# A change to a kernel

A Trainium2 kernel in Tile. Each change is traced through the code before it is run; then its result is given, and at the end why.

## The inputs

From the reference program:

~~~python
kernel_name = 'mk_prb_d1_jaxref_r4_ea2a1b'
~~~

The reference program's inputs, by name, type and shape:

~~~text
L0_attn_u: float32 [1, 2048, 1024]
L0_attn_Lambda_ri: float32 [64, 2]
L0_attn_p_ri: float32 [64, 2]
L0_attn_q_ri: float32 [64, 2]
L0_attn_Vc_ri: float32 [64, 64, 2]
L0_attn_Ct_ri: float32 [1, 64, 2]
L0_attn_Bp: float32 [64, 1]
L0_attn_D: float32 [1]
L0_attn_log_step: float32 [1]
L0_ffn_gate_Wq: int32 [2752, 512]
L0_ffn_up_Wq: int32 [2752, 512]
L0_ffn_down_Wq: int32 [1024, 1376]
L0_ffn_gate_scale: float32 [2752, 16]
L0_ffn_gate_zero: float32 [2752, 16]
L0_ffn_up_scale: float32 [2752, 16]
L0_ffn_up_zero: float32 [2752, 16]
L0_ffn_down_scale: float32 [1024, 43]
L0_ffn_down_zero: float32 [1024, 43]
~~~

## The kernel

This version passes the check below.

~~~python
import numpy as np
import concourse.bass as bass
from concourse import mybir
F16 = mybir.dt.float16
F32 = mybir.dt.float32
I32 = mybir.dt.int32
AF = mybir.ActivationFunctionType
ALU = mybir.AluOpType
PSUM = bass.MemoryType.PSUM
DRAM = bass.MemoryType.DRAM
P = 128
T = 2048
H = 1024
INTER = 2752
NPAIR = 10
NJ = 21
N_GRAN = 2 * NJ + 1 + 2 * NPAIR + 2
G_MIX = 2 * NJ
G_WD = G_MIX + 1
S4_AT = 8
BEHIND = {4: 13, 8: (1, 1, 5)}
WD_AT = (4, 5, 6, 7, 12, 13, 14, 15, 16, 17)
XS_AT = range(10, 16)
XS_ORDER = (0, 1, 3, 4, 5, 7)
G_WP = G_WD + 2 * NPAIR
XS = 64.0
WS = 1024.0
HS = 4.0
KS = 64.0
EPS = 1e-5
OFF = np.array([64 * b + 2 * (31 - r) + n for b in range(2) for n in range(2) for r in range(32)])
PROD = {1: (0, 3), 2: (1, 1), 3: (6, 0), 4: (3, 6), 5: (2, 2), 6: (5, 5), 7: (4, 4)}
GROUPS = [(0, 4), (4, 7), (7, 10)]
class Engine:
    def __init__(self, tc, engine):
        self.tc, self.engine, self.pin, self.last = tc, engine, False, None
    def __getattr__(self, name):
        method = getattr(self.engine, name)
        def issue(*args, **kw):
            if not self.pin:
                return method(*args, **kw)
            if self.last is None:
                self.last = method(*args, **kw)
            else:
                with self.tc.issue_after(self.last.ins):
                    self.last = method(*args, **kw)
            return self.last
        return issue
def build(nc, tc, x, xp, raw_d, sz_d, par_d, vct_d, tab_d, csrow_d, out):
    from contextlib import ExitStack
    es = ExitStack()
    with es:
        pool = lambda name, **k: es.enter_context(tc.tile_pool(name=name, **k))
        dr = pool("dr", bufs=1, space=DRAM)
        cst = pool("cst", bufs=1)
        u8 = pool("u8", bufs=14)
        hp_ = pool("h", bufs=10)
        hfp = pool("hf", bufs=3)
        psp = pool("ps", bufs=8, space=PSUM)
        XSP = [[dr.tile([P, 2, 4, 512], F16, name=f"XSP{c}{f}") for f in range(4)] for c in range(2)]
        HSP = [dr.tile([7, P, NPAIR, 1024], F16, name=f"HSP{c}") for c in range(2)]
        HPL = [dr.tile([P, 2, 3, 512], F16, name=f"HPL{c}") for c in range(2)]
        WDN = dr.tile([7, P, NPAIR, 1024], F16, name="WDN")
        WPN = dr.tile([P, 2, 2048], F16, name="WPN")
        KP = dr.tile([2, 1280], F16, name="KP")
        def htile(name):
            return hp_.tile([P, 512], F32, tag="h", name=name)
        def bank(name):
            return psp.tile([P, 512], F32, tag="ps", name=name)
        V, A = Engine(tc, nc.vector), Engine(tc, nc.scalar)
        SP, G, PE = Engine(tc, nc.sync), nc.gpsimd, nc.tensor
        warm = cst.tile([P, 1], F32, name="warm")
        G.memset(warm, 0.0)
        A.activation(warm, warm, AF.Silu)
        mhalf = cst.tile([P, 1], F32, name="mhalf")
        G.memset(mhalf, -0.5)
        xf = {}
        def xtile(cp, f):
            if (cp, f) not in xf:
                xf[cp, f] = u8.tile([P, 2, 4, 512], F16, tag="u8", name=f"x{cp}_{f}")
            return xf[cp, f]
        def split(dst, src):
            A.copy(dst[:, 0], src)
            V.tensor_tensor(dst[:, 1], src, dst[:, 0], ALU.subtract)
        def to_xt(cp, f, s, src):
            SP.dma_start_transpose(
                xtile(cp, f).rearrange("p a b c -> p (a b) c")[:, :, s * P : (s + 1) * P],
                src.rearrange("p a b -> p (a b)"),
            )
        def piece(name):
            return hfp.tile([P, 2, 2, 512], F16, tag="hf", name=name)
        xin = {}
        def fetch(*ts):
            for t in ts:
                xin[t] = u8.tile([P, 2048], F32, tag="u8", name=f"n{t}")
                SP.dma_start(xin[t][:, 0:1024], xp[t * P : (t + 1) * P, :])
        rs, los = {}, {}
        def norm_stat(t):
            st = cst.tile([P, 2, 6], F32, tag="st", bufs=3, name=f"st{t}")
            for i in range(2):
                V.bn_stats(st[:, i, :], xin[t][:, 512 * i : 512 * i + 512])
            mv = cst.tile([P, 2], F32, tag="mv", bufs=3, name=f"mv{t}")
            V.bn_aggr(mv, st)
            r = rs[t] = cst.tile([P, 2], F32, tag="rs", bufs=3, name=f"rs{t}")
            G.tensor_scalar(r[:, 0:1], mv[:, 1:2], EPS, XS**-2, ALU.add, ALU.mult)
            G.tensor_tensor(r[:, 0:1], r[:, 0:1], mhalf, ALU.pow)
            G.tensor_scalar(r[:, 1:2], mv[:, 0:1], r[:, 0:1], -1.0, ALU.mult, ALU.mult)
        def halves(t):
            pc = xin[t][:, 1024:2048].bitcast(F16).rearrange("p (a b c) -> p a b c", a=2, b=2)
            return xin[t][:, 0:1024].rearrange("p (a b) -> p a b", a=2), pc
        def norm_hi(t):
            xv, pc = halves(t)
            A.activation(xv, xv, AF.Identity, bias=rs[t][:, 1:2], scale=rs[t][:, 0:1])
            A.copy(pc[:, :, 0], xv)
        def norm_lo(t):
            xv, pc = halves(t)
            los[t] = V.tensor_tensor(pc[:, :, 1], xv, pc[:, :, 0], ALU.subtract)
            cp, c, s = t // 8, t // 4 % 2, t % 4
            for i in range(2):
                to_xt(cp, (3, 1, 7, 0)[2 * c + i], s, pc[:, i])
        def norm(t):
            norm_stat(t)
            norm_hi(t)
            norm_lo(t)
        def combine(cp):
            def hl(f, half):
                return [xtile(cp, f)[:, i, 2 * half : 2 * half + 2, :] for i in range(2)]
            sub, add = ALU.subtract, ALU.add
            a = [None, None]
            def into(half, f0, sign, f1, dst):
                h0, l0 = hl(f0, half)
                if f1 is None:
                    V.tensor_tensor(dst, h0, a[half], sub)
                    V.tensor_tensor(dst, dst, l0, add)
                else:
                    h1, l1 = hl(f1, half)
                    V.tensor_tensor(dst, h0, h1, sub)
                    V.tensor_tensor(dst, dst, l0, add)
                    V.tensor_tensor(dst, dst, l1, sub)
            def less(half, f):
                for part in hl(f, half):
                    V.tensor_tensor(a[half], a[half], part, sub)
            def hi(half, f, src):
                A.copy(hl(f, half)[0], src)
            def lo(half, f, src):
                h, l = hl(f, half)
                los[cp, half, f] = V.tensor_tensor(l, src, h, sub)
            for half in range(2):
                a[half] = (piece(f"ta{cp}{half}").rearrange("p a b c -> p (a b c)").bitcast(F32)
                           .rearrange("p (a b) -> p a b", a=2))
                into(half, 7, sub, 3, a[half])
                hi(half, 2, a[half])
                yield
            for half in range(2):
                lo(half, 2, a[half])
                into(half, 0, sub, None, a[half])
                hi(half, 5, a[half])
                yield
            c = [xtile(cp, 4).rearrange("p a b c -> p a (b c)").bitcast(F32)[:, :, 512 * half : 512 * half + 512]
                 for half in range(2)]
            for half in range(2):
                lo(half, 5, a[half])
                into(half, 1, sub, None, c[half])
                hi(half, 6, c[half])
                yield
            for half in range(2):
                less(half, 3)
                lo(half, 6, c[half])
                hi(half, 4, a[half])
                yield
            for half in range(2):
                lo(half, 4, a[half])
        ea = ExitStack()
        with ea:
            poola = lambda name, **k: ea.enter_context(tc.tile_pool(name=name, **k))
            wfp = poola("wf", bufs=4)
            natp = poola("nat", bufs=2)
            dqp = poola("dq", bufs=2)
            rawt = {}
            def load_raw(gi):
                raw = dqp.tile([P, 16, 32], I32, tag="raw", name=f"raw{gi}")
                ld = SP if gi < 4 or gi == G_MIX else G
                ld.dma_start(raw, raw_d[gi].rearrange("p (a b) -> p a b", a=16))
                sz = dqp.tile([P, 2, 16], F32, tag="sz", bufs=4, name=f"sz{gi}")
                ld.dma_start(sz, sz_d[gi])
                return raw, sz
            def unpack(gi):
                raw, sz = load_raw(gi) if gi not in rawt else rawt.pop(gi)
                w = dqp.tile([P, 7, 256], F32, tag="w", bufs=2, name=f"w{gi}")
                wv = w.rearrange("p a b -> p (a b)")[:, 0:1024]
                q = wv.bitcast(I32).rearrange("p (a b c) -> p a b c", a=16, b=2)
                V.tensor_scalar(q[:, :, 0, :], raw, 4, 15, ALU.logical_shift_right, ALU.bitwise_and)
                V.tensor_scalar(q[:, :, 1, :], raw, 15, None, ALU.bitwise_and)
                return w, sz
            def scale_v(w, sz):
                w3 = w.rearrange("p a b -> p (a b)")[:, 0:1024].rearrange("p (a b) -> p a b", a=16)
                bc = lambda k: sz[:, k].unsqueeze(2).to_broadcast([P, 16, 64])
                V.tensor_tensor(w3, w3.bitcast(I32), bc(1), ALU.subtract)
                V.scalar_tensor_tensor(w3, w3, WS, bc(0), ALU.mult, ALU.mult)
            def scale_a(gi, w, sz):
                wv = w.rearrange("p a b -> p (a b)")
                sc = dqp.tile([P, 2, 16], F32, tag="sc", name=f"sc{gi}")
                G.tensor_scalar(sc[:, 0], sz[:, 0], WS, None, ALU.mult)
                G.tensor_tensor(sz[:, 1], sz[:, 1], sc[:, 0], ALU.mult)
                G.tensor_scalar(sc[:, 1], sz[:, 1], -1.0, None, ALU.mult)
                for g in range(16):
                    A.activation(
                        wv[:, 64 * g : 64 * g + 64], wv[:, 64 * g : 64 * g + 64].bitcast(I32), AF.Identity,
                        bias=sc[:, 1, g : g + 1], scale=sc[:, 0, g : g + 1],
                    )
            def dequant(gi, on_act=True):
                w, sz = unpack(gi)
                if on_act:
                    scale_a(gi, w, sz)
                else:
                    scale_v(w, sz)
                return w
            def factors(gi, w, b_side):
                op = ALU.subtract if b_side else ALU.add
                V.tensor_tensor(w[:, 4], w[:, 0], w[:, 2], ALU.subtract)
                V.tensor_tensor(w[:, 2], w[:, 2], w[:, 3], op)
                if b_side:
                    V.tensor_tensor(w[:, 5], w[:, 0], w[:, 2], ALU.subtract)
                else:
                    V.tensor_tensor(w[:, 5], w[:, 2], w[:, 0], ALU.subtract)
                V.tensor_tensor(w[:, 6], w[:, 1], w[:, 5], ALU.subtract)
                nat = natp.tile([P, 7, 2, 256], F16, tag="nat", name=f"nat{gi}")
                split(nat.rearrange("p f a b -> p a f b"), w)
                return nat
            def plain_hi(gi, w):
                nat = natp.tile([P, 2, 1024], F16, tag="nat", name=f"natp{gi}")
                A.copy(nat[:, 0], w.rearrange("p a b -> p (a b)")[:, :1024])
                return nat
            def plain_lo(nat, w):
                V.tensor_tensor(nat[:, 1], w.rearrange("p a b -> p (a b)")[:, :1024], nat[:, 0], ALU.subtract)
            def plain_t(gi, nat):
                wf = wtile(gi)
                last[0] = SP.dma_start_transpose(wf[:, 0:16, :], nat.rearrange("p a b -> p (a b)"))
                return wf
            def mix_t(nat):
                for i in range(2):
                    SP.dma_start_transpose(wtile(i)[:, 16:24, :], nat[:, i])
            wft = {}
            def wtile(gi):
                if gi not in wft:
                    wft[gi] = wfp.tile([P, 28, P], F16, tag="wf", name=f"wf{gi}")
                return wft[gi]
            last = [None]
            def keep_x(cp, f):
                with tc.issue_after(last[0].ins):
                    SP.dma_start(XSP[cp][f], xf[cp, (3, 1, 7, 0)[f]])
            def load_w(j):
                r = []
                for gi in (2 * j, 2 * j + 1):
                    if gi in BEHIND:
                        with tc.issue_after(los[BEHIND[gi]].ins):
                            w, sz = unpack(gi)
                        scale_a(gi, w, sz)
                    else:
                        w = dequant(gi)
                    nat = factors(gi, w, False)
                    wf = wtile(gi)
                    last[0] = SP.dma_start_transpose(wf, nat.rearrange("p a b c -> p (a b c)"))
                    r.append(wf)
                return r
            def load_wd(p):
                for kq in range(2):
                    gi = G_WD + 2 * p + kq
                    nat = factors(gi, dequant(gi), True)
                    SP.dma_start(
                        WDN[:, :, p, 512 * kq : 512 * kq + 512].rearrange("f p c -> p f c"),
                        nat.rearrange("p f a b -> p f (a b)"),
                    )
            def load_wp(i):
                gi = G_WP + i
                w = dequant(gi)
                nat = plain_hi(gi, w)
                plain_lo(nat, w)
                SP.dma_start(WPN[:, i, :], nat.rearrange("p a b -> p (a b)"))
            PASS = ((0, 0), (0, 1), (1, 0))
            def plain(ps, w, cp, c, ts=slice(0, 512)):
                xt = [xtile(cp, f) for f in ((3, 1), (7, 0))[c]]
                for k in range(8):
                    for n, (wi, xi) in enumerate(PASS):
                        PE.matmul(ps[:, ts], w(k, wi), xt[k // 4][:, xi, k % 4, ts],
                                  start=(k == 0 and n == 0), stop=(k == 7 and n == 2))
            def mix(cp, c):
                ps = bank(f"mix{cp}{c}")
                plain(ps, lambda k, wi: wtile(wi)[:, 16 + k, :], cp, c)
                return ps
            def mix_h(cp, c, ps):
                hi = slice(64, 128)
                sa = htile(f"msa{cp}{c}")
                A.activation(sa[hi], ps[0:64], AF.Silu, scale=1.0 / (XS * WS))
                V.scalar_tensor_tensor(sa[hi], ps[hi], HS / (XS * WS), sa[hi], ALU.mult, ALU.mult)
                pc = htile(f"mpc{cp}{c}").bitcast(F16).rearrange("p (a b) -> p a b", a=2)
                A.copy(pc[hi, 0], sa[hi])
                V.tensor_tensor(pc[hi, 1], sa[hi], pc[hi, 0], ALU.subtract)
                SP.dma_start(HPL[cp][0:64, c, 2, :], pc[hi, 0])
                SP.dma_start(HPL[cp][64:128, c, 2, :], pc[hi, 1])
            slots = {}
            def gate_up(j, cp, wf):
                def prod(i, ps, start, stop):
                    fa, fb = PROD[i]
                    xt = xtile(cp, fb)
                    for kt in range(4):
                        for n, (wi, xi) in enumerate(PASS):
                            PE.matmul(
                                ps, wf[kt // 2][:, 4 * fa + 2 * wi + kt % 2, :], xt[:, xi, kt, :],
                                start=(start and kt == 0 and n == 0), stop=(stop and kt == 3 and n == 2),
                                skip_group_check=not start,
                            )
                nm = f"{j}_{cp}"
                isc = 1.0 / (XS * WS)
                bA, bB = bank("A" + nm), bank("B" + nm)
                prod(1, bA, True, True)
                u2 = htile("u2_" + nm)
                A.copy(u2, bA)
                prod(6, bB, True, True)
                V.tensor_tensor(u2, bB, u2, ALU.add)
                prod(2, bA, False, True)
                sa = htile("sa_" + nm)
                A.activation(sa, bA, AF.Silu, scale=isc)
                bC = bank("C" + nm)
                prod(7, bC, True, True)
                u3 = htile("u3_" + nm)
                V.tensor_tensor(u3, bC, u2, ALU.add)
                bD = bank("D" + nm)
                prod(5, bD, True, True)
                hb = htile("hb_" + nm)
                V.tensor_tensor(hb, bD, u3, ALU.add)
                prod(4, bC, False, True)
                ha = htile("ha_" + nm)
                V.tensor_tensor(ha, bC, u2, ALU.add)
                V.scalar_tensor_tensor(ha, ha, HS * isc, sa, ALU.mult, ALU.mult)
                prod(3, bD, False, True)
                V.tensor_tensor(u2, bD, u2, ALU.add)
                A.activation(u2, u2, AF.Silu, scale=isc)
                V.scalar_tensor_tensor(hb, hb, HS * isc, u2, ALU.mult, ALU.mult)
                finish_h(j, cp, ha, hb)
            def gate_up_plain(j, cp, c, wf, by_tile=False):
                nm = f"{j}_{cp}{c}"
                isc = 1.0 / (XS * WS)
                bg, bu = bank("g" + nm), bank("u" + nm)
                for ts in [slice(s * P, s * P + P) for s in range(4)] if by_tile else [slice(0, 512)]:
                    for m, ps in ((0, bg), (1, bu)):
                        plain(ps, lambda k, wi: wf[k % 4 // 2][:, 8 * wi + 4 * m + k // 4 * 2 + k % 2, :], cp, c, ts)
                h = htile("h_" + nm)
                A.activation(h, bg, AF.Silu, scale=isc)
                V.scalar_tensor_tensor(h, bu, HS * isc, h, ALU.mult, ALU.mult)
                return h
            def finish_h(j, cp, ha, hb):
                nm = f"{j}_{cp}"
                if j == NJ - 1:
                    pc = piece("hpl" + nm)
                    split(pc[:, 0], ha)
                    split(pc[:, 1], hb)
                    SP.dma_start(HPL[cp][:, :, 0:2, :], pc)
                    return
                if j % 2 == 0:
                    slots[cp] = (ha, hb)
                    return
                s0, s2 = slots.pop(cp)
                s1, s3 = ha, hb
                pr = j // 2
                def emit(f0, srcs):
                    pc = piece(f"hf{nm}_{f0}")
                    for i, s in enumerate(srcs):
                        split(pc[:, i], s)
                    n = len(srcs)
                    SP.dma_start(
                        HSP[cp][f0 : f0 + n, :, pr, :].rearrange("f p c -> p f c"),
                        pc[:, :n].rearrange("p f a b -> p f (a b)"),
                    )
                emit(0, (s0, s1))
                s4 = htile("s4_" + nm)
                V.tensor_tensor(s4, s0, s2, ALU.subtract)
                V.tensor_tensor(s2, s2, s3, ALU.add)
                V.tensor_tensor(s0, s2, s0, ALU.subtract)
                V.tensor_tensor(s1, s1, s0, ALU.subtract)
                emit(5, (s0, s1))
                emit(2, (s2, s3))
                emit(4, (s4,))
            s4p = cst.tile([P, 208], F32, name="s4p")
            sm, wx, cf, tmp = s4p[:, 0:32], s4p[:, 32:36], s4p[:, 36:44], s4p[:, 44:46]
            sv = s4p[:, 48:112].rearrange("p (a b) -> p a b", a=8)
            w12 = s4p[:, 112:208].rearrange("p (a b) -> p a b", a=12)
            sgn, ebase = sm[:, 26:27], sm[:, 27:28]
            def s4_coefficients():
                vct = dqp.tile([P, 512], F32, tag="raw", name="s4v")
                SP.dma_start(sm[:, 0:28], par_d)
                SP.dma_start(vct[0:64, 0:257], vct_d)
                G.tensor_scalar(sm[:, 30:31], sm[:, 25:26], -1.0, None, ALU.mult)
                G.tensor_tensor(sm[:, 31:32], ebase, sm[:, 30:31], ALU.pow)
                G.tensor_scalar(sm[:, 28:29], sm[:, 31:32], 2.0, None, ALU.mult)
                G.tensor_scalar(sm[:, 29:31], sm[:, 16:18], -1.0, None, ALU.mult)
                pb = bank("s4b")
                PE.matmul(pb[:, 0:1], vct[0:64, 0:128], vct[0:64, 256:257], start=True, stop=True)
                PE.matmul(pb[:, 1:2], vct[0:64, 128:256], vct[0:64, 256:257], start=True, stop=True)
                V.tensor_tensor(wx[:, 0:1], pb[:, 0:1], sgn, ALU.mult)
                V.tensor_tensor(wx[:, 1:2], sm[:, 22:23], sgn, ALU.mult)
                V.tensor_copy(wx[:, 2:3], pb[:, 1:2])
                V.tensor_copy(wx[:, 3:4], sm[:, 23:24])
                for a in range(2):
                    ur, ui = sm[:, 18 + 2 * a : 19 + 2 * a], sm[:, 19 + 2 * a : 20 + 2 * a]
                    V.tensor_scalar(tmp, wx[:, 2:4], ui, None, ALU.mult)
                    V.scalar_tensor_tensor(cf[:, 2 * a : 2 * a + 2], wx[:, 0:2], ur, tmp, ALU.mult, ALU.add)
                    V.tensor_scalar(tmp, wx[:, 0:2], ui, None, ALU.mult)
                    V.scalar_tensor_tensor(cf[:, 4 + 2 * a : 6 + 2 * a], wx[:, 2:4], ur, tmp, ALU.mult, ALU.subtract)
            def s4_cauchy(qt):
                work = natp.tile([P, 4, 256], F32, tag="nat", name=f"s4n{qt}")
                cs, sn, di, d2 = (work[:, i] for i in range(4))
                SP.dma_start(cs, csrow_d[0, 256 * qt : 256 * qt + 256].partition_broadcast(P))
                SP.dma_start(sn, csrow_d[1, 256 * qt : 256 * qt + 256].partition_broadcast(P))
                V.tensor_scalar(sn, sn, sm[:, 28:29], None, ALU.mult)
                V.scalar_tensor_tensor(di, cs, sm[:, 30:31], sn, ALU.mult, ALU.add)
                V.tensor_scalar(cs, cs, sm[:, 29:30], None, ALU.mult)
                V.tensor_tensor(d2, di, di, ALU.mult)
                V.tensor_tensor(sn, cs, cs, ALU.mult)
                V.tensor_tensor(d2, d2, sn, ALU.add)
                V.reciprocal(d2, d2)
                V.tensor_tensor(sn[0:64], cs[0:64], d2[0:64], ALU.mult)
                V.scalar_tensor_tensor(sn[64:128], di[64:128], -1.0, d2[64:128], ALU.mult, ALU.mult)
                rr = sn.rearrange("p (a b) -> p b a", b=8)
                ps = bank(f"s4s{qt}")
                rows = slice(32 * qt, 32 * qt + 32)
                for l1 in range(8):
                    PE.matmul(ps[rows, 8 * l1 : 8 * l1 + 8], rr[:, l1, :], cf, start=True, stop=True)
                V.tensor_copy(s4p[rows, 48:112], ps[rows, 0:64])
            def s4_kernel():
                big = dqp.tile([P, 1280], F32, tag="w", name="s4a")
                tab, tab2, z = big[:, 0:512], big[:, 512:784], big[:, 784:1168]
                SP.dma_start(tab, tab_d[0])
                SP.dma_start(tab2[0:8], tab_d[1, 0:8, 0:272])
                co, si = sm[:, 0:8], sm[:, 8:16]
                S = lambda i: sv[:, :, i]
                W = lambda i: w12[:, i, :]
                tt = V.tensor_tensor
                M, AD, SB = ALU.mult, ALU.add, ALU.subtract
                tt(W(0), S(1), S(2), M)
                tt(W(2), S(5), S(6), M)
                tt(W(0), W(0), W(2), SB)
                tt(W(1), S(1), S(6), M)
                tt(W(2), S(5), S(2), M)
                tt(W(1), W(1), W(2), AD)
                tt(W(0), W(0), co, M)
                tt(W(1), W(1), co, M)
                tt(W(3), S(3), co, M)
                V.tensor_scalar(W(3), W(3), 1.0, None, AD)
                tt(W(4), S(7), co, M)
                tt(W(5), W(3), W(3), M)
                tt(W(2), W(4), W(4), M)
                tt(W(5), W(5), W(2), AD)
                V.reciprocal(W(5), W(5))
                tt(W(6), W(0), W(3), M)
                tt(W(2), W(1), W(4), M)
                tt(W(6), W(6), W(2), AD)
                tt(W(6), W(6), W(5), M)
                tt(W(6), S(0), W(6), SB)
                tt(W(7), W(1), W(3), M)
                tt(W(2), W(0), W(4), M)
                tt(W(7), W(7), W(2), SB)
                tt(W(7), W(7), W(5), M)
                tt(W(7), S(4), W(7), SB)
                tt(W(8), W(6), co, M)
                tt(W(2), W(7), si, M)
                tt(W(8), W(8), W(2), SB)
                tt(W(9), W(7), co, M)
                tt(W(2), W(6), si, M)
                tt(W(9), W(9), W(2), AD)
                py = bank("s4y")
                pk = py[0:8, 256:384]
                PE.matmul(py[0:8, 0:256], W(8), tab[:, 0:256], start=True, stop=False)
                PE.matmul(py[0:8, 0:256], W(9), tab[:, 256:512], start=False, stop=True)
                tc_, ts_ = tab2[0:8, 0:128], tab2[0:8, 128:256]
                yr, yi = py[0:8, 0:128], py[0:8, 128:256]
                zt = z[0:8, 256:384]
                tt(z[0:8, 0:128], yr, tc_, M)
                tt(zt, yi, ts_, M)
                tt(z[0:8, 0:128], z[0:8, 0:128], zt, SB)
                tt(z[0:8, 128:256], yr, ts_, M)
                tt(zt, yi, tc_, M)
                tt(z[0:8, 128:256], z[0:8, 128:256], zt, AD)
                PE.matmul(pk, tab2[0:8, 256:264], z[0:8, 0:128], start=True, stop=False)
                PE.matmul(pk, tab2[0:8, 264:272], z[0:8, 128:256], start=False, stop=True)
                k = z[:, 256:384]
                V.tensor_copy(k[0:8], pk)
                V.scalar_tensor_tensor(k[0:1, 0:1], sm[0:1, 24:25], KS, k[0:1, 0:1], M, AD)
                kh = cst.tile([8, 2, P], F16, tag="s4kh", name="s4kh")
                split(kh, k[0:8])
                zr = cst.tile([2, P], F16, tag="s4zr", name="s4zr")
                G.memset(zr, 0.0)
                SP.dma_start(KP[:, 0:128], zr)
                SP.dma_start(KP[:, 128:1152].rearrange("a (b c) -> b a c", b=8), kh)
            V.pin = A.pin = SP.pin = True
            fetch(0)
            rawt[0] = load_raw(0)
            rawt[1] = load_raw(1)
            fetch(1, 2)
            rawt[G_MIX] = load_raw(G_MIX)
            fetch(3, 4)
            norm_stat(0)
            w0, s0 = unpack(0)
            w1, s1 = unpack(1)
            norm_hi(0)
            scale_v(w0, s0)
            scale_a(1, w1, s1)
            norm_lo(0)
            norm_stat(1)
            nat0 = plain_hi(0, w0)
            norm_hi(1)
            plain_lo(nat0, w0)
            wt = {0: [plain_t(0, nat0)]}
            norm_stat(2)
            norm_lo(1)
            nat1 = plain_hi(1, w1)
            norm_hi(2)
            plain_lo(nat1, w1)
            wt[0].append(plain_t(1, nat1))
            fetch(5)
            rawt[2] = load_raw(2)
            norm_stat(3)
            norm_lo(2)
            norm_hi(3)
            wq, sq = unpack(G_MIX)
            scale_a(G_MIX, wq, sq)
            fetch(6)
            rawt[3] = load_raw(3)
            norm_stat(4)
            norm_lo(3)
            norm_hi(4)
            norm_stat(5)
            natm = plain_hi(G_MIX, wq)
            norm_lo(4)
            plain_lo(natm, wq)
            mix_t(natm)
            fetch(7)
            w2, s2 = unpack(2)
            norm_hi(5)
            scale_a(2, w2, s2)
            w3, s3 = unpack(3)
            scale_v(w3, s3)
            norm_lo(5)
            nat3 = plain_hi(3, w3)
            plain_lo(nat3, w3)
            fetch(8)
            norm_stat(6)
            norm_hi(6)
            nat2 = plain_hi(2, w2)
            plain_lo(nat2, w2)
            wt[1] = [plain_t(2, nat2), plain_t(3, nat3)]
            fetch(9)
            norm_stat(7)
            norm_lo(6)
            norm_hi(7)
            norm_lo(7)
            fetch(10, 11)
            norm_stat(8)
            V.pin = A.pin = SP.pin = False
            fetch(12)
            def pinned(on):
                V.pin = A.pin = on
            def norms(*steps):
                pinned(True)
                for st in steps:
                    {"S": norm_stat, "H": norm_hi, "L": norm_lo}[st[0]](int(st[1:]))
                pinned(False)
            def run(steps, n=99):
                pinned(True)
                for _ in range(n):
                    if next(steps, 0) == 0:
                        break
                pinned(False)
            h0a = gate_up_plain(0, 0, 0, wt[0], by_tile=True)
            mix_h(0, 0, mix(0, 0))
            h1a = gate_up_plain(1, 0, 0, wt[1])
            mix_h(0, 1, mix(0, 1))
            finish_h(0, 0, h0a, gate_up_plain(0, 0, 1, wt[0]))
            norms("H8", "S9", "L8", "H9", "S10", "L9", "H10", "S11", "L10", "H11", "S12", "L11")
            fetch(13)
            t0 = combine(0)
            xtile(0, 2), xtile(0, 5)
            norms("H12", "S13", "L12", "H13")
            fetch(14, 15)
            norms("L13")
            run(t0, 1)
            norms("S14")
            run(t0, 1)
            norms("H14", "S15", "H15", "L14")
            run(t0, 1)
            norms("L15")
            finish_h(1, 0, h1a, gate_up_plain(1, 0, 1, wt[1]))
            run(t0)
            keep_x(0, 2)
            mix_h(1, 0, mix(1, 0))
            h0b = gate_up_plain(0, 1, 0, wt[0])
            h1b = gate_up_plain(1, 1, 0, wt[1])
            wt[2] = load_w(2)
            wt[3] = load_w(3)
            mix_h(1, 1, mix(1, 1))
            finish_h(0, 1, h0b, gate_up_plain(0, 1, 1, wt[0]))
            h1c = gate_up_plain(1, 1, 1, wt[1])
            keep_x(1, 2)
            run(combine(1))
            finish_h(1, 1, h1b, h1c)
            gate_up(2, 0, wt[2])
            gate_up(3, 0, wt[3])
            for j in range(2, NJ):
                if 3 <= j < NJ - 1:
                    wt[j + 1] = load_w(j + 1)
                if j > 3:
                    gate_up(j, 0, wt[j])
                if j in WD_AT:
                    load_wd(WD_AT.index(j))
                gate_up(j, 1, wt[j])
                if j == NJ - 2:
                    load_wp(0)
                    load_wp(1)
                if j in XS_AT:
                    keep_x(*divmod(XS_ORDER[j - XS_AT[0]], 4))
                if j == S4_AT:
                    s4_coefficients()
                elif S4_AT < j < S4_AT + 5:
                    s4_cauchy(j - S4_AT - 1)
                elif j == S4_AT + 5:
                    s4_kernel()
        bp = pool("b", bufs=1)
        band = bp.tile([P, 2, 1024], F16, name="band")
        for b in range(2):
            for n in range(2):
                p0 = 64 * b + 32 * n
                base = KP[:, 128 - 64 * b - 62 - n :]
                src = bass.AP(base.tensor, base.offset, [[2, 32], [base.ap[0][0], 2], [1, 1024]])
                SP.dma_start(band[p0 : p0 + 32], src)
        wp = bp.tile([P, 2, 2, 1024], F16, name="wp")
        SP.dma_start_transpose(
            wp.rearrange("p a b (c d) -> p (a b c) d", d=P), WPN.rearrange("p a b -> p (a b)")
        )
        osc = 1.0 / (HS * WS)
        def add_split(dst, srcs, op):
            (h0, l0), (h1, l1) = srcs
            n = dst.shape[2]
            t = htile("t")[:, 0:n]
            V.tensor_tensor(t, h0, h1, op)
            V.tensor_tensor(t, t, l0, ALU.add)
            V.tensor_tensor(t, t, l1, op)
            V.tensor_copy(dst[:, 0], t)
            V.tensor_tensor(dst[:, 1], t, dst[:, 0], ALU.subtract)
        diff = bp.tile([P, 2, 768], F16, name="diff")
        for d0, a0, b0 in ((0, 128, 384), (384, 640, 384)):
            a, b = ([band[:, i, c : c + 384] for i in range(2)] for c in (a0, b0))
            add_split(diff[:, :, d0 : d0 + 384], (a, b), ALU.subtract)
        def load_conv(cp):
            hpl = bp.tile([P, 2, 3, 512], F16, tag="hpl", bufs=1, name=f"hpl{cp}")
            SP.dma_start(hpl, HPL[cp])
            xc = []
            for c in range(2):
                for kh in range(2):
                    xt = bp.tile([P, 2, 4, 512], F16, tag="xc", bufs=4, name=f"xc{cp}{c}{kh}")
                    SP.dma_start(xt, XSP[cp][2 * c + kh])
                    xc.append(xt)
            for c in range(2):
                xs = hfp.tile([P, 2, 2, 512], F16, tag="hf", name=f"xs{cp}{c}")
                for k in range(2):
                    a, b = ([xc[2 * c][:, i, m, :] for i in range(2)] for m in (k, k + 2))
                    add_split(xs[:, :, k, :], (a, b), ALU.add)
                xc.append(xs)
            return hpl, xc
        def load_factor(cp, i):
            fa, fb = PROD[i]
            wd, hh = [], []
            for g0, g1 in GROUPS:
                n = g1 - g0
                w = u8.tile([P, n, 2, 2, 256], F16, tag="u8", name=f"wd{cp}_{i}_{g0}")
                SP.dma_start_transpose(
                    w.rearrange("p n a b (c d) -> p (n a b c) d", d=P),
                    WDN[fb, :, g0:g1, :].rearrange("p n c -> p (n c)"),
                )
                wd.append(w)
                h = u8.tile([P, n, 2, 512], F16, tag="u8", name=f"hd{cp}_{i}_{g0}")
                SP.dma_start(h.rearrange("p n a b -> p n (a b)"), HSP[cp][fa, :, g0:g1, :])
                hh.append(h)
            return wd, hh
        PASS = ((0, 0), (0, 1), (1, 0))
        SEQ = (1, 2, 6, 7, 4, 5, 3)
        REST = {2: (0, 0), 4: (1, 0), 5: (1, 1), 3: (0, 1)}
        def product(ps, wd, hh, q, stop):
            for gi, (g0, g1) in enumerate(GROUPS):
                for n in range(g1 - g0):
                    for k, (hi, wi) in enumerate(PASS):
                        PE.matmul(
                            ps.rearrange("p (a b) -> p a b", a=2),
                            hh[gi][:, n, hi, q * P : (q + 1) * P], wd[gi][:, n, :, wi, :],
                            start=(g0 + n == 0 and k == 0), stop=(stop and g1 == NPAIR and n == g1 - g0 - 1 and k == 2),
                        )
        def rest(ps, hpl, xc, c, hh, q):
            again = (c, hh) == REST[5]
            ts = slice(q * P, (q + 1) * P)
            cols = slice(512 * hh, 512 * hh + 512)
            for hi, wi in PASS:
                PE.matmul(ps, hpl[:, c, hi, ts], wp[:, 0, wi, cols], start=False, stop=False, skip_group_check=again)
            PE.matmul(ps, hpl[:, c, 2, ts], wp[:, 1, 0, cols], start=False, stop=False, skip_group_check=again)
            PE.matmul(ps, hpl[0:64, c, 2, ts], wp[0:64, 1, 1, cols], start=False, stop=False, skip_group_check=again)
            if hh:
                xt = xc[2 * c]
                for k in range(2):
                    for xi, bi in PASS:
                        PE.matmul(ps[:, 0:256], xt[:, xi, k + 2, ts], diff[:, bi, P - P * k : P - P * k + 256],
                                  start=False, stop=False, skip_group_check=again)
                for k in range(2):
                    for xi, bi in PASS:
                        PE.matmul(ps[:, 256:512], xt[:, xi, k, ts], diff[:, bi, 512 - P * k : 768 - P * k],
                                  start=False, stop=False, skip_group_check=again)
            xt = xc[2 * c + hh]
            for k in range(4):
                for n, (xi, bi) in enumerate(PASS):
                    PE.matmul(ps[:, P * k : 512], xt[:, xi, k, ts], band[:, bi, 0 : 512 - P * k],
                              start=False, stop=(k == 3 and n == 2), skip_group_check=again)
        def common(xs, name, q):
            pc = bank(name)
            for k in range(2):
                for n, (xi, bi) in enumerate(PASS):
                    PE.matmul(pc[:, 0:256], xs[:, xi, k, q * P : (q + 1) * P], band[:, bi, 512 - P * k : 768 - P * k],
                              start=(k == 0 and n == 0), stop=(k == 1 and n == 2))
            return pc
        def finish(ps, u, cp, c, hh, q, pc=None):
            t0 = 1024 * cp + 512 * c + P * q
            cols = slice(512 * hh, 512 * hh + 512)
            o = htile(f"o{cp}{c}{hh}{q}")
            SP.dma_start(o, x[t0 : t0 + P, cols])
            if hh:
                uv = u.rearrange("p (a b) -> p a b", a=2)
                V.tensor_tensor(uv, uv, pc[:, 0:256].unsqueeze(1).to_broadcast([P, 2, 256]), ALU.add)
            V.scalar_tensor_tensor(o, u, osc, o, ALU.mult, ALU.add)
            V.scalar_tensor_tensor(o, ps, osc, o, ALU.mult, ALU.add)
            SP.dma_start(out[t0 : t0 + P, cols], o)
        for cp in range(2):
            u2, u3 = {}, {}
            hpl = xc = None
            for i in SEQ:
                wd, hh = load_factor(cp, i)
                if i == 1:
                    hpl, xc = load_conv(cp)
                banks = {}
                for q in range(4):
                    if i == 3:
                        pc = common(xc[4], f"c{cp}0{q}", q)
                    ps = banks[q] = bank(f"o{cp}_{i}_{q}")
                    product(ps, wd, hh, q, i not in REST or i == 5)
                    if i in REST and i != 5:
                        rest(ps, hpl, xc, *REST[i], q)
                    if i == 1:
                        u2[q] = htile(f"v2_{cp}{q}")
                        A.copy(u2[q], ps)
                    elif i == 2:
                        finish(ps, u2[q], cp, 0, 0, q)
                    elif i == 6:
                        V.tensor_tensor(u2[q], ps, u2[q], ALU.add)
                    elif i == 7:
                        u3[q] = htile(f"v3_{cp}{q}")
                        V.tensor_tensor(u3[q], ps, u2[q], ALU.add)
                    elif i == 4:
                        finish(ps, u3[q], cp, 1, 0, q)
                    elif i == 5:
                        V.tensor_tensor(u2[q], ps, u2[q], ALU.add)
                    else:
                        finish(ps, u2[q], cp, 0, 1, q, pc)
                if i == 5:
                    for q in range(4):
                        rest(banks[q], hpl, xc, *REST[5], q)
                        finish(banks[q], u3[q], cp, 1, 1, q, common(xc[5], f"c{cp}1{q}", q))
def _blocks(a):
    n = a.shape[1] // P
    return a.reshape(a.shape[0], n, P)[:, :, OFF].reshape(a.shape[0], n * P)
def _packed(w):
    return w.reshape(w.shape[0], -1, 32)[:, :, ::-1]
def _granules(i):
    gq, uq, dq = (_packed(i[f"L0_ffn_{n}_Wq"]) for n in ("gate", "up", "down"))
    par = {n: (i[f"L0_ffn_{n}_scale"], i[f"L0_ffn_{n}_zero"]) for n in ("gate", "up", "down")}
    raw = np.empty((N_GRAN, P, 512), np.int32)
    sz = np.empty((N_GRAN, P, 2, 16), np.float32)
    def rows(n, q, r, kh, kq):
        g = slice(8 * kh + 4 * kq, 8 * kh + 4 * kq + 4)
        return q[r][:, g].reshape(P, 128), [a[r][:, g] for a in par[n]]
    for j in range(NJ):
        r = P * j + OFF
        for kq in range(2):
            b = [rows(n, q, r, kh, kq) for n, q in (("gate", gq), ("up", uq)) for kh in range(2)]
            raw[2 * j + kq] = np.concatenate([v[0] for v in b], 1)
            for k in range(2):
                sz[2 * j + kq, :, k] = np.concatenate([v[1][k] for v in b], 1)
    r = P * NJ + OFF[:64]
    raw[G_MIX] = np.concatenate([gq[r], uq[r]]).reshape(P, 512)
    for k in range(2):
        sz[G_MIX, :, k] = np.concatenate([par["gate"][k][r], par["up"][k][r]])
    for p in range(NPAIR):
        for kq in range(2):
            for s, (odd, hh) in enumerate(((1, 1), (1, 0), (0, 1), (0, 0))):
                for m in range(2):
                    r = P * (4 * hh + 2 * kq + m) + np.arange(P)
                    g = slice(4 * p + 2 * odd, 4 * p + 2 * odd + 2)
                    gi, c = G_WD + 2 * p + kq, 2 * s + m
                    raw[gi, :, 64 * c : 64 * c + 64] = dq[r][:, g].reshape(P, 64)
                    for k in range(2):
                        sz[gi, :, k, 2 * c : 2 * c + 2] = par["down"][k][r][:, g]
    for t, g in enumerate(((40, 41), (42, 42))):
        g = list(g)
        for hb in range(8):
            r = P * hb + np.arange(P)
            raw[G_WP + t, :, 64 * hb : 64 * hb + 64] = dq[r][:, g].reshape(P, 64)
            for k in range(2):
                sz[G_WP + t, :, k, 2 * hb : 2 * hb + 2] = par["down"][k][r][:, g]
    return raw, sz
def _tables():
    l = np.arange(H)
    csrow = np.stack([np.cos(np.pi * l / H), np.sin(np.pi * l / H)])
    a = np.arange(P)
    th = 2 * np.pi * np.outer(a, a) / P
    c, s = np.cos(th), np.sin(th)
    tab = np.zeros((2, P, 512))
    tab[0] = np.concatenate([c, s, -s, c], 1)
    tw = 2 * np.pi * np.outer(np.arange(8), a) / H
    d8 = 2 * np.pi * np.outer(np.arange(8), np.arange(8)) / 8
    tab[1, :8, :272] = np.concatenate(
        [np.cos(tw), np.sin(tw), np.cos(d8) * KS / H, -np.sin(d8) * KS / H], 1)
    small = np.zeros((P, 18))
    phi = np.pi * (np.arange(8)[None] + 8 * a[:, None]) / H
    small[:, 0:8], small[:, 8:16] = np.cos(phi), np.sin(phi)
    small[:64, 16], small[64:, 16] = 1, -1
    small[:, 17] = np.e
    return [v.astype(np.float32) for v in (csrow, tab, small)]
def kernel(**inputs):
    import concourse.bacc as _bacc
    import concourse.tile as _tile
    from concourse.bass_utils import run_bass_kernel_spmd as _run
    i = {k: np.asarray(v) for k, v in inputs.items()}
    x = i["L0_attn_u"].reshape(T, H)
    lam, p, q, vc = (i[f"L0_attn_{n}_ri"] for n in ("Lambda", "p", "q", "Vc"))
    ct = i["L0_attn_Ct_ri"].reshape(64, 2)
    both = lambda a: np.concatenate([a, a])
    raw, sz = _granules(i)
    csrow, tab, small = _tables()
    vr, vi = vc[..., 0].T, vc[..., 1].T
    wvec = np.stack([np.concatenate([p[:, 0], p[:, 1]]), np.concatenate([p[:, 1], p[:, 0]])], 1)
    dls = np.broadcast_to(np.concatenate([i["L0_attn_D"], i["L0_attn_log_step"]]), (P, 2))
    arrays = {
        "x": x,
        "xp": _blocks(x),
        "raw": raw,
        "sz": sz,
        "par": np.concatenate([small[:, 0:16], both(lam), both(np.concatenate([ct, q], 1)), wvec, dls, small[:, 16:18]], 1),
        "vct": np.concatenate([vr, vi, vi, vr, i["L0_attn_Bp"]], 1),
        "tab": tab,
        "csrow": csrow,
    }
    arrays = {k: np.ascontiguousarray(v) for k, v in arrays.items()}
    nc = _bacc.Bacc("TRN2", target_bir_lowering=False, num_devices=1)
    args = [
        nc.dram_tensor(f"in_{k}", a.shape, mybir.dt.from_np(a.dtype), kind="ExternalInput").ap()
        for k, a in arrays.items()
    ]
    out = nc.dram_tensor("out", (T, H), F32, kind="ExternalOutput").ap()
    with _tile.TileContext(nc, schedule_with_timeline_sim=True) as tc:
        build(nc, tc, *args, out)
    r = _run(nc, [{f"in_{k}": a for k, a in arrays.items()}], core_ids=[0])
    return r.results[0]["out"].reshape(1, T, H)
~~~

## The check

Each version is built for the chip and then run in the instruction-level simulator with its race detector on. The run must end, and the outputs must be finite and agree with the reference within bounds. A version can fail by a data race, a semaphore race, a deadlock, NaN or inf, wrong values, a read of memory that it has not written, or a refusal by the build. The simulator fills memory that was never written with NaN and refuses most reads of bytes that still belong to an earlier tile. Tile gives a tile its slot at its first write; tiles of one tag take their slots in the order in which the code first writes them, while other ready work may be reordered; a deadlock over slots is found when the kernel is built.

## Change 1, to the kernel above

~~~diff
--- before.py
+++ after.py
@@ -18,8 +18,9 @@
 G_MIX = 2 * NJ
 G_WD = G_MIX + 1
 S4_AT = 8
+FETCH = {4: 13, 5: 13, 6: 15, 7: 15, 8: 15, 9: 15}
 BEHIND = {4: 13, 8: (1, 1, 5)}
-WD_AT = (4, 5, 6, 7, 12, 13, 14, 15, 16, 17)
+WD_AT = (5, 6, 7, 9, 11, 13, 14, 15, 16, 17)
 XS_AT = range(10, 16)
 XS_ORDER = (0, 1, 3, 4, 5, 7)
 G_WP = G_WD + 2 * NPAIR
@@ -104,7 +105,7 @@
             r = rs[t] = cst.tile([P, 2], F32, tag="rs", bufs=3, name=f"rs{t}")
             G.tensor_scalar(r[:, 0:1], mv[:, 1:2], EPS, XS**-2, ALU.add, ALU.mult)
             G.tensor_tensor(r[:, 0:1], r[:, 0:1], mhalf, ALU.pow)
-            G.tensor_scalar(r[:, 1:2], mv[:, 0:1], r[:, 0:1], -1.0, ALU.mult, ALU.mult)
+            rs[t, 0] = G.tensor_scalar(r[:, 1:2], mv[:, 0:1], r[:, 0:1], -1.0, ALU.mult, ALU.mult)
         def halves(t):
             pc = xin[t][:, 1024:2048].bitcast(F16).rearrange("p (a b c) -> p a b c", a=2, b=2)
             return xin[t][:, 0:1024].rearrange("p (a b) -> p a b", a=2), pc
@@ -134,9 +135,10 @@
                     V.tensor_tensor(dst, dst, l0, add)
                 else:
                     h1, l1 = hl(f1, half)
+                    d = hl(2, half)[1]
+                    V.tensor_tensor(d, l0, l1, sub)
                     V.tensor_tensor(dst, h0, h1, sub)
-                    V.tensor_tensor(dst, dst, l0, add)
-                    V.tensor_tensor(dst, dst, l1, sub)
+                    V.tensor_tensor(dst, dst, d, add)
             def less(half, f):
                 for part in hl(f, half):
                     V.tensor_tensor(a[half], a[half], part, sub)
@@ -185,6 +187,9 @@
                 ld.dma_start(sz, sz_d[gi])
                 return raw, sz
             def unpack(gi):
+                if gi in FETCH:
+                    with tc.issue_after(rs[FETCH[gi], 0].ins):
+                        rawt[gi] = load_raw(gi)
                 raw, sz = load_raw(gi) if gi not in rawt else rawt.pop(gi)
                 w = dqp.tile([P, 7, 256], F32, tag="w", bufs=2, name=f"w{gi}")
                 wv = w.rearrange("p a b -> p (a b)")[:, 0:1024]
@@ -197,13 +202,15 @@
                 bc = lambda k: sz[:, k].unsqueeze(2).to_broadcast([P, 16, 64])
                 V.tensor_tensor(w3, w3.bitcast(I32), bc(1), ALU.subtract)
                 V.scalar_tensor_tensor(w3, w3, WS, bc(0), ALU.mult, ALU.mult)
-            def scale_a(gi, w, sz):
-                wv = w.rearrange("p a b -> p (a b)")
+            def scale_c(gi, sz):
                 sc = dqp.tile([P, 2, 16], F32, tag="sc", name=f"sc{gi}")
                 G.tensor_scalar(sc[:, 0], sz[:, 0], WS, None, ALU.mult)
                 G.tensor_tensor(sz[:, 1], sz[:, 1], sc[:, 0], ALU.mult)
                 G.tensor_scalar(sc[:, 1], sz[:, 1], -1.0, None, ALU.mult)
-                for g in range(16):
+                return sc
+            def scale_a(w, sc, groups=range(16)):
+                wv = w.rearrange("p a b -> p (a b)")
+                for g in groups:
                     A.activation(
                         wv[:, 64 * g : 64 * g + 64], wv[:, 64 * g : 64 * g + 64].bitcast(I32), AF.Identity,
                         bias=sc[:, 1, g : g + 1], scale=sc[:, 0, g : g + 1],
@@ -211,7 +218,7 @@
             def dequant(gi, on_act=True):
                 w, sz = unpack(gi)
                 if on_act:
-                    scale_a(gi, w, sz)
+                    scale_a(w, scale_c(gi, sz))
                 else:
                     scale_v(w, sz)
                 return w
@@ -255,7 +262,7 @@
                     if gi in BEHIND:
                         with tc.issue_after(los[BEHIND[gi]].ins):
                             w, sz = unpack(gi)
-                        scale_a(gi, w, sz)
+                        scale_a(w, scale_c(gi, sz))
                     else:
                         w = dequant(gi)
                     nat = factors(gi, w, False)
@@ -318,9 +325,6 @@
                 A.copy(u2, bA)
                 prod(6, bB, True, True)
                 V.tensor_tensor(u2, bB, u2, ALU.add)
-                prod(2, bA, False, True)
-                sa = htile("sa_" + nm)
-                A.activation(sa, bA, AF.Silu, scale=isc)
                 bC = bank("C" + nm)
                 prod(7, bC, True, True)
                 u3 = htile("u3_" + nm)
@@ -329,6 +333,9 @@
                 prod(5, bD, True, True)
                 hb = htile("hb_" + nm)
                 V.tensor_tensor(hb, bD, u3, ALU.add)
+                prod(2, bA, False, True)
+                sa = htile("sa_" + nm)
+                A.activation(sa, bA, AF.Silu, scale=isc)
                 prod(4, bC, False, True)
                 ha = htile("ha_" + nm)
                 V.tensor_tensor(ha, bC, u2, ALU.add)
@@ -498,64 +505,69 @@
             rawt[1] = load_raw(1)
             fetch(1, 2)
             rawt[G_MIX] = load_raw(G_MIX)
-            fetch(3, 4)
+            fetch(3)
+            rawt[2] = load_raw(2)
+            fetch(4)
             norm_stat(0)
             w0, s0 = unpack(0)
             w1, s1 = unpack(1)
             norm_hi(0)
             scale_v(w0, s0)
-            scale_a(1, w1, s1)
             norm_lo(0)
+            nat0 = plain_hi(0, w0)
+            scale_v(w1, s1)
             norm_stat(1)
-            nat0 = plain_hi(0, w0)
-            norm_hi(1)
             plain_lo(nat0, w0)
             wt = {0: [plain_t(0, nat0)]}
+            nat1 = plain_hi(1, w1)
             norm_stat(2)
-            norm_lo(1)
-            nat1 = plain_hi(1, w1)
-            norm_hi(2)
+            norm_hi(1)
             plain_lo(nat1, w1)
             wt[0].append(plain_t(1, nat1))
             fetch(5)
-            rawt[2] = load_raw(2)
+            wq, sq = unpack(G_MIX)
+            cq = scale_c(G_MIX, sq)
+            rawt[3] = load_raw(3)
+            norm_lo(1)
+            norm_hi(2)
             norm_stat(3)
+            scale_a(wq, cq, range(6))
+            norm_hi(3)
+            scale_a(wq, cq, range(6, 16))
             norm_lo(2)
-            norm_hi(3)
-            wq, sq = unpack(G_MIX)
-            scale_a(G_MIX, wq, sq)
             fetch(6)
-            rawt[3] = load_raw(3)
+            w2, s2 = unpack(2)
+            scale_v(w2, s2)
+            norm_lo(3)
+            fetch(7)
             norm_stat(4)
-            norm_lo(3)
-            norm_hi(4)
             norm_stat(5)
             natm = plain_hi(G_MIX, wq)
-            norm_lo(4)
+            norm_hi(4)
+            nat2 = plain_hi(2, w2)
+            norm_hi(5)
             plain_lo(natm, wq)
             mix_t(natm)
-            fetch(7)
-            w2, s2 = unpack(2)
-            norm_hi(5)
-            scale_a(2, w2, s2)
             w3, s3 = unpack(3)
             scale_v(w3, s3)
+            plain_lo(nat2, w2)
+            wt[1] = [plain_t(2, nat2)]
+            nat3 = plain_hi(3, w3)
+            norm_stat(6)
+            norm_lo(4)
+            plain_lo(nat3, w3)
+            wt[1].append(plain_t(3, nat3))
+            norm_hi(6)
+            fetch(8)
+            norm_stat(7)
+            norm_hi(7)
             norm_lo(5)
-            nat3 = plain_hi(3, w3)
-            plain_lo(nat3, w3)
-            fetch(8)
-            norm_stat(6)
-            norm_hi(6)
-            nat2 = plain_hi(2, w2)
-            plain_lo(nat2, w2)
-            wt[1] = [plain_t(2, nat2), plain_t(3, nat3)]
             fetch(9)
-            norm_stat(7)
             norm_lo(6)
-            norm_hi(7)
+            fetch(10)
             norm_lo(7)
-            fetch(10, 11)
             norm_stat(8)
+            fetch(11)
             V.pin = A.pin = SP.pin = False
             fetch(12)
             def pinned(on):
~~~

### Trace

1. Hunks in order.
   - Constants: new `FETCH` map; `WD_AT` becomes (5,6,7,9,11,13..17).
   - `norm_stat`: `rs[t, 0]` keeps the Pool instruction.
   - `into`: `d = hl(2, half)[1]`, an F16 half tile of tag u8, is a new scratch.
   - `unpack`: for gi 4..9 the load is issued after a Pool instruction (tags raw, sz).
   - `scale_a` is split into `scale_c` and `scale_a(w, sc, groups)`; the callers follow.
   - `gate_up`: `prod(2, bA, ...)` and `sa` move after `hb` (PSUM tag ps, tag h).
   - Prologue: the pinned order of fetches, loads, norms and dequants changes (tags u8, raw, sz, w, nat, rs).

2. `WD_AT` has ten entries: 5,6,7,9,11,13,14,15,16,17. `WD_AT.index(j)` gives p=0 at j=5, p=4 at j=11 and p=9 at j=17. All lie in `range(2, NJ)`, so every column block of `WDN` is written once. At j=9 and 11 the granules share tag nat with `s4_cauchy`, whose tile is 4096 bytes against 7168 for `nat`. Each of those tiles has only backward dependencies (transpose, DMA or matmul), so no slot waits on later code.

3. Are the `FETCH` keys set before use? `load_w(2)` asks for `rs[13, 0]`, made by "S13" in the norms before it. `load_w(3)` and `load_w(4)` ask for `rs[15, 0]`, made by "S15". The tuple key `(13, 0)` does not collide with the integer key 13, which `norm_hi` reads as `rs[t]`. `G` is the bare Pool engine, whose result has `.ins` as `V.tensor_tensor` has in `los`. For gi >= 4 `ld = SP if gi < 4 or gi == G_MIX else G` selects Pool, the same engine as the anchor, so the edge does bind.

4. Can those edges close a cycle? `rs[13, 0]` and `rs[15, 0]` depend on pinned Vector work on n13 and n15, none of which needs w4 or later. The raw loads wait for slots freed by unpacks of earlier granules. The edges point backward. For gi=4 and gi=8 the block nests inside `issue_after(los[...])`, with anchors on Vector outside and Pool inside. Whether the builder restores the outer block is not printed; even if it dropped the outer edge, only a scheduling preference would be lost, since data dependencies are tracked separately.

5. Raw loads in the prologue, tag raw with 2 slots. First writes: raw0, raw1, rawMIX, raw2, raw3. SP now holds raw2 before `unpack(0)` and `unpack(1)` in the code. Could SP block Vector? SP runs fetch 0, raw0, raw1, fetch 1, 2, rawMIX (needs raw0 released), fetch 3, raw2 (needs raw1 released), fetch 4. Vector starts with stat0, unpack0, unpack1, needing n0, raw0 and raw1 only, all ahead of the blocked entries. Both slots are freed. raw3 follows `unpack(G_MIX)` in the code and takes its slot. sz has 4 slots; sz3 takes that of s0, done with `scale_v(w0, s0)`. This closes on the first Vector entries.

6. Tag w, 2 slots: w0, w1, wq, w2, w3. wq needs w0, whose last reader `plain_lo(nat0, w0)` precedes `unpack(G_MIX)` on Vector. w2 needs w1, ended by `plain_lo(nat1, w1)`. w3 needs wq; `plain_lo(natm, wq)` stands just ahead of `unpack(3)`, and `plain_hi(G_MIX, wq)` comes before that on ACT. Groups `range(6)` and `range(6, 16)` cover all 16 before `plain_hi`. w1 and w2 now use `scale_v`, (q - z)·1024·s, equal to the affine form of `scale_a`.

7. Tag nat, 2 slots: nat0, nat1, natm, nat2, nat3. natm needs `plain_t(0)`, nat2 needs `plain_t(1)`, both earlier on SP. nat3 is written on ACT by `plain_hi(3, w3)` after `mix_t(natm)` on SP, which waits for `plain_lo(natm, wq)`; none waits on nat3. wf has four tiles in four slots.

8. Norm order. Each lo follows its hi: hi1 before lo1, hi2 before lo2, hi3 before lo3, hi4 before lo4, hi5 before lo5, and 6 and 7 likewise. Each stat follows its fetch; stat8 follows `fetch(8)`. For rs with 3 slots, stat4 and stat5 precede hi4, but hi1, hi2 and hi3 are already issued. stat6 takes rs3's slot, and stat8 takes rs5's after hi5. Nothing stalls.

9. u8, 14 slots: n0..n4, x0_3, x0_1, n5, n6, n7, x0_7, x0_0, n8, n9 fill them. n10 takes a slot released after `norm_lo(0)`'s transposes, and n11 the next. The rest follows the former order up to x0_2.

10. New scratch `d`. Does it clobber live data? It is the low plane of tile 2, columns `2*half : 2*half+2`, and the only call with f1 is `into(half, 7, sub, 3, ...)`. `d` is written as l0 - l1, read once by `V.tensor_tensor(dst, dst, d, add)`, and later overwritten by `lo(half, 2, a[half])`. Nobody reads plane 1 of tile 2 as a factor before then. Shapes are all [P, 2, 512]; F16 SBUF output is legal as in `norm_lo`. Its first write moves from ACT to Vector within the same first step of `combine`, after `fetch(14, 15)` and "L13". The fifteenth-plus u8 slot it needs comes from n10, whose lo and transposes precede it. For cp=1 the tile is created there by `xtile`.

11. Precision of `d`: lows are about 2^-11 of the value, and rounding to F16 leaves about 2^-22 relative, the order already lost by the hi/lo split. Values are scaled by XS=64, so most lows stay clear of the subnormal floor.

12. `gate_up`: bA holds product 1, `A.copy(u2, bA)` reads it, and `prod(2, bA, False, True)` now adds later, after products 6, 7 and 5 in bB, bC and bD. Could a `start=True` there clear bA's bits? The Trainium skill's PSUM page limits the clearing to the 2 KiB bank holding the output; bA keeps its own bank and slot until `sa` reads it. Four live banks of eight fit. `sa` is ready before `ha` uses it.

13. Tag h, 10 slots: first writes become u2, u3, hb, sa, ha. The worst case is four kept tiles in `slots` plus five, nine. `s4` comes after u3 and sa are released. `slots`, `finish_h` and the sums are unchanged, so no deadlock follows.

14. Weighing: no certain fault was found. The riskiest new access is `d` in tile 2's low plane, closed by `lo(half, 2, a[half])` rewriting it after its only read. The remaining doubt is nested `issue_after` and slot timing in the repinned prologue. The forecast is that it passes.

Verdict before the run: it passes the check (chance of passing: 89 in 100).

### Result

The version passed the check.

## Why change 1 passed

A near version deadlocked:

~~~text
DeadlockException: Deadlock detected!
Tile w3_306 (needed by I-307, InstTensorScalarPtr from kernel.py::48) is waiting for a slot of tag 'w' of pool 'dq' (bufs=2); all of that tag's slots are held by w2_292, w42_244.
If the tiles on a line above must be live at the same time, raise bufs= for their tag or give some of them another tag.
  line 884, in kernel: with _tile.TileContext(nc, schedule_with_timeline_sim=True) as tc:
~~~

From that version to this one (the hunks that bear on the fault; 6 others are left out):

~~~diff
--- before.py
+++ after.py
@@ -550,27 +541,27 @@
             norm_lo(3)
             fetch(7)
+            norm_stat(4)
+            norm_stat(5)
             natm = plain_hi(G_MIX, wq)
+            norm_hi(4)
             nat2 = plain_hi(2, w2)
-            w3, s3 = unpack(3)
+            norm_hi(5)
             plain_lo(natm, wq)
             mix_t(natm)
+            w3, s3 = unpack(3)
             scale_v(w3, s3)
             plain_lo(nat2, w2)
             wt[1] = [plain_t(2, nat2)]
-            norm_stat(4)
             nat3 = plain_hi(3, w3)
-            norm_hi(4)
+            norm_stat(6)
+            norm_lo(4)
             plain_lo(nat3, w3)
             wt[1].append(plain_t(3, nat3))
-            norm_stat(5)
-            norm_hi(5)
-            norm_lo(4)
+            norm_hi(6)
             fetch(8)
-            norm_stat(6)
-            norm_hi(6)
+            norm_stat(7)
+            norm_hi(7)
             norm_lo(5)
             fetch(9)
-            norm_stat(7)
-            norm_hi(7)
             norm_lo(6)
             fetch(10)
~~~

Tag `w` has two slots, first written in the order w0, w1, wq (`w42`), w2, w3, and `plain_lo(nat2, w2)` comes after `unpack(3)`, so w3 must take wq's slot. The last reader of wq is `plain_lo(natm, wq)`, a Vector subtraction. `V.pin` is True in this stretch, and `Engine` chains each Vector instruction after the one before it.

This version writes `plain_lo(natm, wq)`, then `mix_t(natm)`, then `w3, s3 = unpack(3)`. The reader of wq therefore comes before the write that needs its slot, and the slot can be freed. The subtraction's own input, `natm = plain_hi(G_MIX, wq)`, is earlier on the pinned Scalar queue.

The near version put `w3, s3 = unpack(3)` before `plain_lo(natm, wq)`. Its message says that `w3_306`, needed by `I-307` (an `InstTensorScalarPtr`, which fits a `V.tensor_scalar` of `unpack`), waits while the slots are held by `w2_292` and `w42_244`. The pinned `unpack(3)` waits for wq's release, and the releasing subtraction is chained behind it. w2 cannot help either: `plain_lo(nat2, w2)` also comes after `unpack(3)`.

The deciding rule is in the code (`bufs=2` and the pin), and the message confirms it. The near version found no program, so nothing of it reaches a chip.

The trace in hindsight. The forecast was right. Step 6 decided it: "w3 needs wq; `plain_lo(natm, wq)` stands just ahead of `unpack(3)`" is exactly the order the near version reversed. Step 14 ranked the scratch `d` as riskiest instead and left the w order inside "slot timing in the repinned prologue".

Recounted: five w tiles on two slots, five raw tiles on two with raw3 in the mix granule's slot, fourteen u8 tiles before n10, nine h tiles.

Step 4 left open how nested `issue_after` blocks behave, which is not printed; the pass shows only that this build closes no cycle. Step 11's precision was an estimate; the pass settles that the values stay within the check's bounds.

To carry over. When reordering a pinned instruction stream, list each tag's tiles in first-write order, and where the last reader of the tile whose slot is reused and the new tile's first write are on the same pinned engine, check that the reader stands before the write.
